# A change to a kernel

A Trainium2 kernel in raw Bass. Each change is traced through the code before it is run; then its result is given, and at the end why.

## The inputs

From the reference program:

~~~python
kernel_name = 'mk_decoder_postln_d1_seqx_r4_547b1c'
~~~

The reference program's inputs, by name, type and shape:

~~~text
x: float32 [2, 1024, 256]
ctx_1024: float32 [2, 77, 256]
mask_1x1xSxS2_ff0: float32 [1, 1, 1024, 77]
L0_attn_norm1_w: float32 [256]
L0_attn_norm2_w: float32 [256]
L0_attn_g_wq: float32 [256, 256]
L0_attn_g_kv_down: float32 [256, 64]
L0_attn_g_k_up: float32 [64, 64]
L0_attn_g_v_up: float32 [64, 64]
L0_attn_g_wo: float32 [256, 256]
L0_attn_l_wq: float32 [256, 256]
L0_attn_l_wk: float32 [256, 64]
L0_attn_l_wv: float32 [256, 64]
L0_attn_l_wo: float32 [256, 256]
L0_xattn_Wq: float32 [256, 256]
L0_xattn_bq: float32 [256]
L0_xattn_Wk: float32 [256, 256]
L0_xattn_bk: float32 [256]
L0_xattn_Wv: float32 [256, 256]
L0_xattn_bv: float32 [256]
L0_xattn_Wo: float32 [256, 256]
L0_xattn_bo: float32 [256]
L0_ffn_router_w: float32 [8, 256]
L0_ffn_gate_w: float32 [8, 1024, 256]
L0_ffn_up_w: float32 [8, 1024, 256]
L0_ffn_down_w: float32 [8, 256, 1024]
~~~

## The kernel

This version passes the check below. Parts that the changes do not touch are left out, as marked.

~~~python
from contextlib import ExitStack
import numpy as np
import concourse.bass as bass
from concourse import mybir
P = 128
NB, S, D = 2, 1024, 256
T = NB * S
NT = T // P
TB = S // P
DC = D // P
H, G, HD = 16, 4, 16
HG = H // G
LAT = 64
WIN = 64
U = 4
NI = NT // U
XB = U // 2
QKV = (H + 2 * G) * HD
QKH = H + G
VW = 3 * HD + 1
BG = NB * G
EPS_RMS, EPS_LN = 1e-6, 1e-5
SCALE = float(HD) ** -0.5
HIDE = -30000.0
F32, F32R = mybir.dt.float32, mybir.dt.float32r
BF16, F16 = mybir.dt.bfloat16, mybir.dt.float16
ALU = mybir.AluOpType
ACT = mybir.ActivationFunctionType
AX = mybir.AxisListType
ds = bass.ds
GLOBAL_UNITS = [(q, k) for q in range(TB) for k in range(q + 1)]
GLOBAL_STEPS = [[(q, k, P) for q, k in GLOBAL_UNITS[n:n + 2]] for n in range(0, len(GLOBAL_UNITS), 2)]
LOCAL_STEPS = [[(q, q, P)] + [(q, q - 1, WIN)] * (q > 0) for q in range(TB)]
STEPS = [GLOBAL_STEPS, LOCAL_STEPS]
DONE = [[max(n for n, step in enumerate(steps) if step[-1][0] >= q and step[0][0] <= q) for q in range(TB)]
        for steps in STEPS]
BASE = [0, BG * len(GLOBAL_STEPS)]
SLOTS = 3
REUSE = [[next(d for d in range(1, 9) if (n - d) % len(steps) % SLOTS == n % SLOTS) for n in range(len(steps))]
         for steps in STEPS]
CL = 77
CH = H // 2
CS = 2 * U
FMAX = float(np.finfo(np.float32).max)
E, FI = 8, 1024
FC = FI // P
FP = FC // 2
BLK = 256
BA = BLK // P
NBLK = (2 * T + E * (BLK - 1)) // BLK
NJ = T // BLK
THIRD = DC * FI
START = 5
def build_decoder(nc, x, wq0, kvdT, kvup, wo0, wq1, wk1, wv1, wo1, n1, n2, rope, tri,
                  ctxT, mask, xwq, xwk, xwv, xwo, xbq, xbk, xbv, xbo, router, experts, small, out):
    ctx = ExitStack()
    with ctx:
        def sb(name, shape, dt=F32):
            return ctx.enter_context(nc.sbuf_tensor(name, shape, dt))
        def sem(name):
            return ctx.enter_context(nc.semaphore(name))
        X = sb("X", [P, NT, D])
        tri_sb = sb("tri_sb", [P, 4, P])
        identF = tri_sb[:, 3, :]
# ... lines 65 to 68 left out
        ST = sb("ST", [P, NT, 6])
        MV = sb("MV", [P, NT, 2])
        EB = sb("EB", [P, NBLK], mybir.dt.int32)
        SLOT = sb("SLOT", [P, 2, NT], mybir.dt.uint32)
        CO = sb("CO", [P, 2, NT])
        ONES = sb("ONES", [P, P])
        middle = ExitStack()
        def mb(name, shape, dt=F32):
            return middle.enter_context(nc.sbuf_tensor(name, shape, dt))
        ssq = mb("ssq", [P, NT])
        XN = mb("XN", [P, U, D])
        XT = mb("XT", [P, U, DC, P])
        WX = mb("WX", [P, 4, DC, D])
        ctx_sb = mb("ctx_sb", [P, DC, NB * CL])
        xb = mb("xb", [P, 2, DC])
        BV = mb("BV", [CL, D])
        BO = mb("BO", [P, D])
        KZ = mb("KZ", [P, NB, DC, CH, CL])
        VX = mb("VX", [CL, NB, H, HD + 1])
        MF = mb("MF", [P, NT, CL])
        RW = mb("RW", [P, DC, E])
        LG = mb("LG", [P, NT, E])
        early = ExitStack()
        def eb(name, shape, dt=F32):
            return early.enter_context(nc.sbuf_tensor(name, shape, dt))
        OA = eb("OA", [P, NT, D])
        W = [eb(f"W{l}", [P, DC, QKV]) for l in range(2)]
        WO = [eb(f"WO{l}", [P, DC, D]) for l in range(2)]
# ... lines 97 to 103 left out
        KB = eb("KB", [P, DC, NB * CL])
        RSF = eb("RSF", [P, SLOTS * 1024])
        RS = RSF[:, 0:2 * U * QKH * HD].rearrange("p (a u n) -> p a u n", a=2, u=U)
        RAW, SQ = RS[:, 0], RS[:, 1]
# ... lines 108 to 112 left out
        RQ = eb("RQ", [P, U * H, HD])
        RK = eb("RK", [P, U * G, HD])
        QS = eb("QS", [P, U * H, 4, HD], F16)
        KS = eb("KS", [P, U * G, 8, HD], F16)
        QT = eb("QT", [P, H // 2, T], F16)
        KT = eb("KT", [P, 2 * G, T], F16)
        VA = eb("VA", [P, NT * G, HD])
        VL1, VL2 = (r[:].rearrange("p u n -> p (u n)")[:, 0:NT * G * HD].rearrange("p (n d) -> p n d", d=HD) for r in (R1, R2))
        VS = eb("VS", [P, NT * G, VW], BF16)
        PF = RSF[:].rearrange("p (s n) -> p s n", s=SLOTS)
        PL = QS[:].rearrange("p n c d -> p (n c d)")[:, 0:SLOTS * 1024].rearrange("p (s n) -> p s n", s=SLOTS)
        OS = eb("OS", [P, 2, HG, HD])
        OR = eb("OR", [P, 2, HG, 1])
        early.close()
        cross = ExitStack()
        def cb(name, shape, dt=F32):
            return cross.enter_context(nc.sbuf_tensor(name, shape, dt))
        XM = cb("XM", [P, DC, U * P])
        QC = cb("QC", [P, DC, U * P])
        CLG = cb("CLG", [P, 2, CH, CL])
        CMX = cb("CMX", [P, 2, CH, 1])
        CPX = cb("CPX", [P, 2, CH, CL])
        CPT = cb("CPT", [CL, CH, P])
        CR = cb("CR", [P, 2, CH, 1])
        OX = cb("OX", [P, U, D])
# ... lines 138 to 141 left out
        SW = cb("SW", [P, NT, 2 * E])
        TOT = cb("TOT", [P, NT, 2 * E])
        GTJ = cb("GTJ", [P, E, NJ])
        LEB = cb("LEB", [P, NBLK, E])
        EBF = cb("EBF", [P, NBLK])
        POSF = cb("POSF", [P, 2, NT])
        cross.close()
        middle.close()
        RAWW = sb("RAWW", [P, 3, THIRD])
        WH = [sb(f"WH{a}", [P, 3, THIRD], F32R) for a in range(2)]
        WL = [sb(f"WL{a}", [P, 3, THIRD], F32R) for a in range(2)]
        XR = sb("XR", [P, 2, BA, D])
        XH = [sb(f"XH{a}", [P, DC, BLK], F32R) for a in range(2)]
        XL = [sb(f"XL{a}", [P, DC, BLK], F32R) for a in range(2)]
        SG = sb("SG", [P, 2, 2, BLK])
        HF = sb("HF", [P, 2, 2, BLK])
        HH = [sb(f"HH{a}", [P, FC, BLK], F32R) for a in range(2)]
        HL = [sb(f"HL{a}", [P, FC, BLK], F32R) for a in range(2)]
        EO = sb("EO", [P, 2, BA, D])
        YB = RAWW[:].rearrange("p w n -> p (w n)")[:, 0:2 * 2 * U * D].rearrange("p (s k u d) -> p s k u d", s=2, k=2, u=U)
        XG = nc.dram_tensor("XG", [NBLK * BLK, D], F32).ap()
        YG = nc.dram_tensor("YG", [NBLK * BLK, D], F32).ap()
        PS = ctx.enter_context(nc.psum_tensor("PS", [P, 8, 512], F32))
# ... lines 165 to 179 left out
        s_xn = sem("s_xn")
        s_xt = sem("s_xt")
        s_xte = sem("s_xte")
# ... lines 183 to 211 left out
        s_xb = sem("s_xb")
        s_cq = sem("s_cq")
        s_cqe = sem("s_cqe")
        s_cs = sem("s_cs")
        s_clog = sem("s_clog")
        s_cmax = sem("s_cmax")
        s_csub = sem("s_csub")
        s_cexp = sem("s_cexp")
        s_cpt = sem("s_cpt")
        s_cpe = sem("s_cpe")
        s_cpv = sem("s_cpv")
        s_crec = sem("s_crec")
        s_con = sem("s_con")
        s_cwo = sem("s_cwo")
        s_cres = sem("s_cres")
# ... lines 227 to 256 left out
        NLOAD = 12 * 16
        NCLOAD = 13 * 16
        NSHARES = 19
        NROUTE = 51
        KZf = KZ[:].rearrange("p b c h k -> p (b c h k)")
        VXf = VX[:].rearrange("k b h d -> k (b h d)")
# ... lines 263 to 266 left out
        before = small_sb[:, 16 + E * NJ + NBLK:]
        NDVE = 5
        NVS = 5
# ... lines 270 to 308 left out
            def load_block(m, par):
                e = sp.value_load(EB[0:1, ds(m, 1)], min_val=0, max_val=E - 1)
                for w in range(3):
                    sp.wait_ge(s_wlo, START + m * 3 + w - 2)
                    sp.dma_start(RAWW[:, w, :], experts[ds(e, 1), :, w * THIRD:(w + 1) * THIRD]
                                 .rearrange("a p n -> p (a n)")).then_inc(s_wl[w], 16)
                sp.wait_ge(s_bt, START + m - 1)
                sp.dma_start(XR[:, par], XG[ds(m * BLK, BLK), :].rearrange("(a p) d -> p a d", p=P)).then_inc(s_xbl[par], 16)
# ... lines 317 to 327 left out
        def _(pool):
# ... lines 329 to 339 left out
            def rotate_and_stack(l, i):
# ... lines 341 to 353 left out
                k2 = KS[:].rearrange("p n (r c) d -> p n r (c d)", r=4)
                pool.tensor_copy(k2[:, :, 1:4, :], k2[:, :, 0:1, :].to_broadcast([P, U * G, 3, 2 * HD])).then_inc(s_stack, 1)
            def split_values(l):
                part = [VS[:, :, c * HD:(c + 1) * HD] for c in range(3)]
                pool.wait_ge(s_split, START + (l + 1) * NI)
                pool.tensor_copy(part[0], VA[:]).then_inc(s_vs, 1)
                pool.wait_ge(s_vs, l * NVS + 1)
                pool.tensor_tensor(VL1, VA[:], part[0], ALU.subtract).then_inc(s_vs, 1)
                pool.wait_ge(s_vs, l * NVS + 2)
                pool.tensor_copy(part[1], VL1).then_inc(s_vs, 1)
                pool.wait_ge(s_vs, l * NVS + 3)
                pool.tensor_tensor(VL2, VL1, part[1], ALU.subtract).then_inc(s_vs, 1)
                pool.wait_ge(s_vs, l * NVS + 4)
                pool.tensor_copy(part[2], VL2).then_inc(s_vs, 1)
            def low_parts(l, it):
                for n, step in enumerate(STEPS[l]):
                    at = BASE[l] + it * len(STEPS[l]) + n
                    cut, cols = low_share(step)
                    pool.wait_ge(s_exp, START + at + 1)
                    pool.wait_ge(s_pv, START + at - REUSE[l][n] + 1)
                    pf = PF[:, n % SLOTS, cut:cols]
                    pool.tensor_tensor(PL[:, n % SLOTS, cut:cols], pf, high_part(pf), ALU.subtract).then_inc(s_lowp, 1)
            for l in range(2):
                with pool.Fori(0, NI) as i:
# ... lines 378 to 382 left out
                with pool.Fori(0, NI) as i:
                    pool.wait_ge(s_xt, START + ((2 * l + 1) * NI + i) * XB)
                    pool.tensor_copy(XN[:], OA[:, ds(i * U, U), :]).then_inc(s_xn, 1)
            pool.sem_inc(s_xb, START)
            with pool.Fori(0, NI) as i:
                pool.wait_ge(s_xn, START + 4 * NI + i + 1)
                pool.tensor_tensor(X[:, ds(i * U, U), :], XN[:], BO[:].unsqueeze(1).to_broadcast([P, U, D]),
                                   ALU.add).then_inc(s_xb, 1)
# ... lines 391 to 397 left out
            def store_block(m, par):
                pool.wait_ge(s_eo, START + m + 1)
                pool.dma_start(YG[ds(m * BLK, BLK), :].rearrange("(a p) d -> p a d", p=P), EO[:, par]).then_inc(s_yg, 16)
                pool.wait_ge(s_yg, 16 * m + 16)
                pool.sem_inc(s_eof, 1)
# ... lines 403 to 416 left out
        def _(act):
# ... lines 418 to 426 left out
            def squares(n, i):
                act.wait_ge(s_ssq, START + n)
                act.activation(RAW.rearrange("p u n -> p (u n)")[:, 0:U * D],
                               X[:, ds(i * U, U), :].rearrange("p u n -> p (u n)"), ACT.Square).then_inc(s_square, 1)
            def tiles_out(k, i):
                for v in range(XB):
                    act.wait_ge(s_xt, START + (k * NI + i) * XB + v + 1)
                    act.copy(XT[:, 2 * v:2 * v + 2].rearrange("p u c n -> p (u c n)"), PS[:, v, :]).then_inc(s_xte, 1)
            def project(l, i):
                n = l * NI + i
                tiles_out(2 * l, i)
                for u in range(U):
                    act.wait_ge(s_proj, START + n * U + u + 1)
                    if u == 0:
                        act.wait_ge(s_split, START + n)
                    act.copy(RAW[:, u, :], ps_p[:, u, 0:QKH * HD])
                    act.copy(VA[:, ds((i * U + u) * G, G), :], ps_p[:, u, QKH * HD:QKV])
                    act.activation(SQ[:, u, :], ps_p[:, u, 0:QKH * HD], ACT.Square).then_inc(s_raw, 1)
                act.wait_ge(s_hss, START + n + 1)
                act.activation(sr[:], ss[:], ACT.Sqrt, bias=eps[:, 0:1], scale=1.0 / HD).then_inc(s_hroot, 1)
            def stacks_out(l, i):
                for u in range(U):
                    act.wait_ge(s_qkt, START + (l * NI + i) * U + u + 1)
                    act.copy(QT[:, :, ds((i * U + u) * P, P)], ps_q).then_inc(s_qe, 1)
            def exponentials(l, it):
                for n, step in enumerate(STEPS[l]):
                    at = BASE[l] + it * len(STEPS[l]) + n
                    cols = sum(HG * w for _, _, w in step)
                    act.wait_ge(s_score, START + at + 1)
                    act.wait_ge(s_pv, START + at - REUSE[l][n] + 1)
                    act.activation(PF[:, n % SLOTS, 0:cols], ps_s[:, n % SLOTS, 0:cols], ACT.Exp, scale=SCALE).then_inc(s_exp, 1)
            act.wait_ge(s_const, 1)
            act.wait_ge(s_loadx, 16 * NI)
            with act.Fori(0, NI) as i:
                squares(i, i)
            for l in range(2):
                act.wait_ge(s_ssq, START + (l + 1) * NI)
                act.activation(root[:], ssq[:], ACT.Sqrt, bias=eps[:, 0:1], scale=1.0 / D).then_inc(s_root, 1)
                project(l, 0)
                with act.Fori(1, NI) as i:
# ... lines 467 to 479 left out
            def roots(n):
                act.wait_ge(s_mv, n)
                act.activation(root[:], MV[:, :, 1], ACT.Sqrt, bias=eps[:, 1:2]).then_inc(s_root, 1)
            def chunks_out(n):
                for v in range(XB):
                    act.wait_ge(s_xt, START + n * XB + v + 1)
                    act.copy(XM[:].rearrange("p c (u n) -> p u c n", u=U)[:, 2 * v:2 * v + 2],
                             PS[:, v, :].rearrange("p (u c n) -> p u c n", u=2, c=DC)).then_inc(s_xte, 1)
            roots(1)
            with act.Fori(0, NI) as i:
                chunks_out(4 * NI + i * 2)
                for o in range(DC):
                    act.wait_ge(s_cq, START + i * DC + o + 1)
                    act.activation(QC[:, o, :], PS[:, 2 + o, :], ACT.Identity, bias=xb[:, 0, o:o + 1]).then_inc(s_cqe, 1)
                for m in range(CS):
                    at = i * CS + m
                    act.wait_ge(s_csub, START + at + 1)
                    act.wait_ge(s_cpt, START + at - 1)
                    act.activation(CPX[:, m % 2], CLG[:, m % 2], ACT.Exp).then_inc(s_cexp, 1)
                    act.wait_ge(s_cpt, START + at + 1)
                    act.copy(CPT[:].rearrange("k h n -> k (h n)"), PS[0:CL, 0:2, :].rearrange("k a n -> k (a n)")).then_inc(s_cpe, 1)
                n = 4 * NI + i * 2 + 1
                for v in range(XB):
                    act.wait_ge(s_xt, START + n * XB + v + 1)
                    act.copy(XT[:, 2 * v:2 * v + 2].rearrange("p u c n -> p (u c n)"), PS[:, v, :]).then_inc(s_xte, 1)
            roots(2)
            with act.Fori(0, NI) as i:
                tiles_out(6, i)
                act.wait_ge(s_rl, START + i + 1)
                act.copy(LG[:, ds(i * U, U), :], PS[:, 2, 0:U * E].rearrange("p (u e) -> p u e", e=E)).then_inc(s_rle, 1)
            act.wait_ge(s_route, 12)
            act.activation(rc["e"][:], rc["d"][:], ACT.Exp).then_inc(s_gap, 1)
            def high_weights(m, par, w):
                act.wait_ge(s_wl[w], 16 * m + 16)
                if w == 0:
                    act.wait_ge(s_gu, START + (m - 1) * FP)
                if w == 2:
                    act.wait_ge(s_down, START + m - 1)
                act.copy(WH[par][:, w, :], RAWW[:, w, :]).then_inc(s_wh, 1)
            def high_rows(m, par):
                act.wait_ge(s_bt, START + m + 1)
                act.copy(XH[par][:].rearrange("p c n -> p (c n)"), PS[:, 7, :]).then_inc(s_bh, 1)
            def expert_block(m, par, first=False, last=False):
                for q in range(FP):
                    at = m * FP + q
# ... lines 525 to 532 left out
                    if q == 0:
                        act.wait_ge(s_down, START + m - 1)
                    act.copy(HH[par][:, 2 * q:2 * q + 2, :], HF[:, q % 2]).then_inc(s_hh, 1)
                    if q == 2 and not last:
                        high_rows(m + 1, 1 - par)
            def block_out(m, par):
                act.wait_ge(s_down, START + m + 1)
                act.wait_ge(s_eof, START + m - 1)
                act.copy(EO[:, par].rearrange("p a d -> p (a d)"), PS[:, 4 + par, :]).then_inc(s_eo, 1)
# ... lines 542 to 553 left out
        def _(dve):
# ... lines 555 to 567 left out
            def sums(n, i):
                dve.wait_ge(s_square, START + n + 1)
                dve.tensor_reduce(ssq[:, ds(i * U, U)], RAW.rearrange("p u n -> p (u n)")[:, 0:U * D]
                                  .rearrange("p (u n) -> p u n", u=U), AX.X, ALU.add).then_inc(s_ssq, 1)
            def normalise(l, i):
                dve.wait_ge(s_xt, START + (2 * l * NI + i) * XB)
                dve.tensor_tensor(XN[:], X[:, ds(i * U, U), :],
                                  rstd[:, ds(i * U, U)].unsqueeze(2).to_broadcast([P, U, D]), ALU.mult).then_inc(s_xn, 1)
# ... lines 576 to 596 left out
            def split(l, i):
                n = l * NI + i
                step = START + n * NDVE
                dve.wait_ge(s_qkt, START + n * U)
                dve.wait_ge(s_dve, step + 4)
                dve.tensor_copy(QS[:, :, 0, :], RQ[:])
                dve.tensor_copy(KS[:, :, 0, :], RK[:]).then_inc(s_dve, 1)
                dve.wait_ge(s_dve, step + 5)
                dve.tensor_tensor(QS[:, :, 2, :], RQ[:], QS[:, :, 0, :], ALU.subtract)
                dve.tensor_tensor(KS[:, :, 1, :], RK[:], KS[:, :, 0, :], ALU.subtract).then_inc(s_split, 1)
            def stacks_out(l, i):
                k4 = KT[:].rearrange("p (g e) t -> p g e t", e=2)
                for u in range(U):
                    t = ds((i * U + u) * P, P)
                    dve.wait_ge(s_qkt, START + (l * NI + i) * U + u + 1)
                    dve.tensor_copy(k4[0:64, :, 0, t], ps_k[0:64])
                    dve.tensor_copy(k4[64:P, :, 1, t], ps_k[64:P]).then_inc(s_ke, 1)
# ... lines 614 to 626 left out
            def finish(l, it, q):
                a, k = q % 2, l * BG * TB + it * TB + q
                dve.wait_ge(s_pv, START + BASE[l] + it * len(STEPS[l]) + DONE[l][q] + 1)
                dve.reciprocal(OR[:, a], ps_o[:, a, :, 3 * HD:VW])
                dve.tensor_reduce(OS[:, a], ps_o[:, a, :, 0:3 * HD].rearrange("p h (c d) -> p h d c", c=3),
                                  AX.X, ALU.add).then_inc(s_osum, 1)
                dve.wait_ge(s_osum, START + k + 1)
                dve.tensor_tensor(OA[:, ds(it // G * TB + q, 1), ds(it % G * (HG * HD), HG * HD)]
                                  .rearrange("p a (h d) -> p (a h) d", h=HG),
                                  OS[:, a], OR[:, a].to_broadcast([P, HG, HD]), ALU.mult).then_inc(s_on, 1)
# ... lines 637 to 664 left out
            for l in range(2):
# ... lines 666 to 683 left out
                with dve.Fori(0, NI) as i:
                    dve.wait_ge(s_oproj, START + (l * NI + i) * U + U)
                    xs = X[:, ds(i * U, U), :]
                    dve.tensor_tensor(xs, xs, ps_p[:, :, 0:D], ALU.add).then_inc(s_res, 1)
                    if l == 0:
                        sums(i + NI, i)
            def means(n):
                dve.wait_ge(s_stat, n * NI)
                for t in range(NT):
                    last = dve.bn_aggr(MV[:, t, :], ST[:, t, :])
                last.then_inc(s_mv, 1)
                dve.wait_ge(s_root, START + 2 + n)
                dve.reciprocal(rstd[:], root[:]).then_inc(s_rstd, 1)
                dve.wait_ge(s_rstd, START + 2 + n)
                dve.wait_ge(s_mv, n)
            def rows(dst, i, u):
                t = i * U + u
                return dve.tensor_scalar(dst, X[:, ds(t, 1), :].rearrange("p a d -> p (a d)"),
                                         MV[:, ds(t, 1), 0], rstd[:, ds(t, 1)], ALU.subtract, ALU.mult)
            def statistics(i):
                for u in range(U):
                    last = dve.bn_stats(ST[:, ds(i * U + u, 1), :].rearrange("p a s -> p (a s)"),
                                        X[:, ds(i * U + u, 1), :].rearrange("p a d -> p (a d)"))
                last.then_inc(s_stat, 1)
            dve.wait_ge(s_x0, 16 * NI)
            dve.wait_ge(s_res, START + 2 * NI)
            with dve.Fori(0, NI) as i:
                xs = X[:, ds(i * U, U), :]
                dve.tensor_tensor(xs, xs, OA[:, ds(i * U, U), :], ALU.add).then_inc(s_bn, 1)
                dve.wait_ge(s_bn, START + i + 1)
                statistics(i)
            means(1)
            with dve.Fori(0, NI) as i:
                dve.wait_ge(s_xt, START + (4 * NI + i * 2) * XB)
                for u in range(U):
                    last = rows(XN[:, u, :], i, u)
                last.then_inc(s_xn, 1)
                def normalise_step(m):
                    u, o, a = m // DC, m % DC, m % 2
                    at = i * CS + m
                    dve.wait_ge(s_cpv, START + at + 1)
                    ps = PS[:, 2 + o, 0:CH * (HD + 1)].rearrange("p (h d) -> p h d", h=CH)
                    dve.reciprocal(CR[:, a], ps[:, :, HD:HD + 1]).then_inc(s_crec, 1)
                    dve.wait_ge(s_crec, START + at + 1)
                    dve.tensor_tensor(OX[:, u, o * P:(o + 1) * P].rearrange("p (h d) -> p h d", h=CH),
                                      ps[:, :, 0:HD], CR[:, a].to_broadcast([P, CH, HD]), ALU.mult).then_inc(s_con, 1)
                for m in range(CS):
                    u, o, a = m // DC, m % DC, m % 2
                    at = i * CS + m
                    dve.wait_ge(s_cs, START + at + 1)
                    dve.wait_ge(s_cexp, START + at - 1)
                    ps = PS[:, 4 + 2 * a:6 + 2 * a, 0:CH // 2 * CL].rearrange("p b (h k) -> p b h k", h=CH // 2)
                    lg = CLG[:, a].rearrange("p (b h) k -> p b h k", b=2)
                    mf = MF[:, ds(i * U + u, 1), :]
                    dve.tensor_tensor(lg, ps, mf.unsqueeze(1).to_broadcast([P, 2, CH // 2, CL]), ALU.subtract).then_inc(s_clog, 1)
                    dve.wait_ge(s_clog, START + at + 1)
                    dve.tensor_reduce(CMX[:, a], CLG[:, a], AX.X, ALU.max).then_inc(s_cmax, 1)
                    dve.wait_ge(s_cmax, START + at + 1)
                    dve.tensor_tensor(CLG[:, a], CLG[:, a], CMX[:, a].to_broadcast([P, CH, CL]), ALU.subtract).then_inc(s_csub, 1)
                    if m:
                        normalise_step(m - 1)
                normalise_step(CS - 1)
                dve.wait_ge(s_cwo, START + i * XB + XB)
                dve.wait_ge(s_xb, START + i + 1)
                xs = X[:, ds(i * U, U), :]
                dve.tensor_tensor(xs, xs, PS[:, 2:4, :].rearrange("p b (u d) -> p (b u) d", u=2), ALU.add).then_inc(s_cres, 1)
                dve.wait_ge(s_cres, START + i + 1)
                statistics(i)
            means(2)
            with dve.Fori(0, NI) as i:
                dve.wait_ge(s_xt, START + (6 * NI + i) * XB)
                for u in range(U):
                    rows(XN[:, u, :], i, u)
                    last = rows(X[:, ds(i * U + u, 1), :].rearrange("p a d -> p (a d)"), i, u)
                last.then_inc(s_xn, 1)
            count = [0]
            def then(ins):
                count[0] += 1
                ins.then_inc(s_route, 1)
                dve.wait_ge(s_route, count[0])
# ... lines 764 to 828 left out
            def low_weights(m, par, w):
                dve.wait_ge(s_wh, START + m * 3 + w + 1)
                if w == 2:
                    dve.wait_ge(s_down, START + m - 1)
                dve.tensor_tensor(WL[par][:, w, :], RAWW[:, w, :], WH[par][:, w, :].bitcast(F32), ALU.subtract).then_inc(s_wlo, 1)
            def low_rows(m, par):
                dve.wait_ge(s_bh, START + m + 1)
                dve.tensor_tensor(XL[par][:].rearrange("p c n -> p (c n)"), PS[:, 7, :],
                                  XH[par][:].rearrange("p c n -> p (c n)").bitcast(F32), ALU.subtract).then_inc(s_bl, 1)
# ... lines 838 to 878 left out
        def _(pe):
# ... lines 880 to 902 left out
            def transposes(k, i):
                pe.wait_ge(s_xn, START + k * NI + i + 1)
                transpose_group(k * NI + i, XN)
            def transpose_group(n, rows):
                pe.wait_ge(s_xte, START + n * XB)
                for v in range(XB):
                    for u in (2 * v, 2 * v + 1):
                        for c in range(DC):
                            last = pe.transpose(ps_x[:, u, c * P:(c + 1) * P], rows[:, u, c * P:(c + 1) * P], identF)
                    last.then_inc(s_xt, 1)
            def products(k, i, w, cols, s_done, done, s_free, free):
                for u in range(U):
                    if u % 2 == 0:
                        pe.wait_ge(s_xte, START + (k * NI + i) * XB + u // 2 + 1)
                    if u == 0:
                        pe.wait_ge(s_free, START + free)
                    for c in range(DC):
                        last = pe.matmul(ps_p[:, u, 0:cols], XT[:, u, c, :], w[:, c, 0:cols],
                                         start=(c == 0), stop=(c == DC - 1))
                    last.then_inc(s_done, 1)
            def stack_transposes(l, i):
                n = l * NI + i
                pe.wait_ge(s_stack, START + n + 1)
                for u in range(U):
                    pe.wait_ge(s_qe, START + n * U + u)
                    pe.wait_ge(s_ke, START + n * U + u)
                    for h in range(H // 2):
                        pe.transpose(ps_q[:, h, :], QS2[:, u * H // 2 + h, :], identH[:])
                    for g in range(G):
                        last = pe.transpose(ps_k[:, g, :], KS2[:, u * G + g, :], identH[:])
                    last.then_inc(s_qkt, 1)
# ... lines 934 to 949 left out
            def values(l, it, n):
# ... lines 951 to 969 left out
                last.then_inc(s_pv, 1)
            def attend(l, it, last=False):
                for n in range(len(STEPS[l])):
                    if n + 2 < len(STEPS[l]):
                        scores(l, it, n + 2)
                    elif not last:
                        scores(l, it + 1, n + 2 - len(STEPS[l]))
                    values(l, it, n)
            def head_column(h, w):
                return ((h % 2) * 2 + h // 2) * w
# ... lines 980 to 982 left out
                def project(i):
                    transposes(2 * l, i)
                    products(2 * l, i, W[l], QKV, s_proj, None, s_raw, (l * NI + i) * U)
# ... lines 986 to 1001 left out
            def cross_scores(b, at, m):
                u, o, a = m // DC, m % DC, m % 2
                if m < DC:
                    pe.wait_ge(s_cqe, START + (b * (NI // NB) + at) * DC + o + 1)
                n = (b * (NI // NB) + at) * CS + m
                pe.wait_ge(s_clog, START + n - 1)
                for j in range(2):
                    w = CH // 2 * CL
                    last = pe.matmul(PS[:, 4 + 2 * a + j, 0:w], QC[:, o, u * P:(u + 1) * P],
                                     KZf[:, ds(((b * DC + o) * 2 + j) * w, w)], start=True, stop=True)
                last.then_inc(s_cs, 1)
            def cross_values(b, at, m):
                o, a = m % DC, m % 2
                n = (b * (NI // NB) + at) * CS + m
                pe.wait_ge(s_cexp, START + n + 1)
                for h in range(CH):
                    last = pe.transpose(PS[0:CL, h // 4, (h % 4) * P:(h % 4 + 1) * P], CPX[:, a, h, :], identF)
                last.then_inc(s_cpt, 1)
                pe.wait_ge(s_cpe, START + n + 1)
                pe.wait_ge(s_con, START + n - 1)
                for h in range(CH):
                    last = pe.matmul(PS[:, 2 + o, h * (HD + 1):(h + 1) * (HD + 1)], CPT[:, h, :],
                                     VXf[:, ds(((b * H) + o * CH + h) * (HD + 1), HD + 1)], start=True, stop=True)
                last.then_inc(s_cpv, 1)
            pe.wait_ge(s_ckz, 1)
            with pe.Fori(0, NB) as b:
                with pe.Fori(0, NI // NB) as gi:
                    i = b * (NI // NB) + gi
                    pe.wait_ge(s_xn, START + 4 * NI + i + 1)
                    transpose_group(4 * NI + i * 2, XN)
                    pe.wait_ge(s_xte, START + (4 * NI + i * 2 + 1) * XB)
                    pe.wait_ge(s_cres, START + i)
                    for o in range(DC):
                        for c in range(DC):
                            last = pe.matmul(PS[:, 2 + o, :], WX[:, 0, c, o * P:(o + 1) * P], XM[:, c, :],
                                             start=(c == 0), stop=(c == DC - 1))
                        last.then_inc(s_cq, 1)
                    for m in range(CS):
                        cross_scores(b, gi, m)
                        if m:
                            cross_values(b, gi, m - 1)
                    cross_values(b, gi, CS - 1)
                    pe.wait_ge(s_con, START + i * CS + CS)
                    transpose_group(4 * NI + i * 2 + 1, OX)
                    for u in range(U):
                        if u % 2 == 0:
                            pe.wait_ge(s_xte, START + (4 * NI + i * 2 + 1) * XB + u // 2 + 1)
                        for c in range(DC):
                            last = pe.matmul(PS[:, 2 + u // 2, (u % 2) * D:(u % 2 + 1) * D], XT[:, u, c, :], WX[:, 3, c, :],
                                             start=(c == 0), stop=(c == DC - 1))
                        if u % 2:
                            last.then_inc(s_cwo, 1)
            with pe.Fori(0, NI) as i:
                pe.wait_ge(s_xn, START + 5 * NI + i + 1)
                transpose_group(6 * NI + i, XN)
                pe.wait_ge(s_xte, START + (6 * NI + i + 1) * XB)
                pe.wait_ge(s_rle, START + i)
                for u in range(U):
# ... lines 1060 to 1064 left out
            pe.matmul(PS[:, 3, 0:NT * 2 * E], ONES[:], SW[:].rearrange("p t e -> p (t e)"), start=True, stop=True)
            pe.matmul(PS[:, 4, 0:NT * E], before, SW[:, :, 0:E], start=True, stop=True).then_inc(s_tot, 1)
            def three(into, hs, ls, hm, lm, start, stop):
                pe.matmul(into, hs, hm, start=start, stop=False, skip_group_check=True)
                pe.matmul(into, hs, lm, start=False, stop=False, skip_group_check=True)
                return pe.matmul(into, ls, hm, start=False, stop=stop, skip_group_check=True)
            def block_rows_in(m, par, half):
                pe.wait_ge(s_xbl[par], 16 * half + 16)
                pe.wait_ge(s_bl, START + m)
                for c in range(DC):
                    for a in range(BA):
                        last = pe.transpose(PS[:, 7, (c * BA + a) * P:(c * BA + a + 1) * P],
                                            XR[:, par, a, c * P:(c + 1) * P], identF)
                last.then_inc(s_bt, 1)
            def down(m, par):
                pe.wait_ge(s_hl, START + m * FP + FP)
                pe.wait_ge(s_wlo, START + m * 3 + 3)
                pe.wait_ge(s_eo, START + m - 1)
                for a in range(BA):
                    for f in range(FC):
                        last = three(PS[:, 4 + par, a * D:(a + 1) * D],
                                     HH[par][:, f, a * P:(a + 1) * P], HL[par][:, f, a * P:(a + 1) * P],
                                     WH[par][:, 2, f * D:(f + 1) * D], WL[par][:, 2, f * D:(f + 1) * D],
                                     start=(a == 0 and f == 0), stop=(f == FC - 1))
                last.then_inc(s_down, 1)
# ... lines 1090 to 1115 left out
def low_share(step):
    cols = sum(HG * w for _, _, w in step)
    return cols * 5 // 8, cols
def high_part(a):
    return a.bitcast(BF16).rearrange("p (n two) -> p n two", two=2)[:, :, 1]
def constants():
    f = np.float32
    rope = np.zeros((P, 2, 2, NT, HD), f)
    for l, base in enumerate((1000000.0, 10000.0)):
# ... lines 1125 to 1127 left out
        both = np.stack([np.repeat(c, 2, 1), np.stack([-s, s], -1).reshape(S, HD)])
        both = np.tile(both.reshape(2, TB, P, HD), (1, NB, 1, 1))
# ... lines 1130 to 1133 left out
    small[:, 16:16 + E * NJ] = np.tile(np.arange(NJ) * BLK, E)
# ... lines 1135 to 1143 left out
_OUT = (NB, S, D)
def kernel(**inputs):
# ... lines 1146 to 1169 left out
    args = [nc.dram_tensor(n, v.shape, _mybir.dt.from_np(v.dtype), kind="ExternalInput").ap() for n, v in arrays.items()]
    args.append(nc.dram_tensor("out_0", (T, D), F32, kind="ExternalOutput").ap())
# ... lines 1172 to 1175 left out
~~~

## The check

Each version is built for the chip and then run in the instruction-level simulator with its race detector on. The run must end, and the outputs must be finite and agree with the reference within bounds. A version can fail by a data race, a semaphore race, a deadlock, NaN or inf, wrong values, a read of memory that it has not written, or a refusal by the build. The simulator fills memory that was never written with NaN and refuses most reads of bytes that still belong to an earlier tile. The race detector takes semaphore waits and drains, with what follows from them, as order. Queue order serves between TensorE's matmuls and transposes, except in the row-tile case below; on another engine it does not order a compute instruction's write after an earlier compute instruction's read, whatever the distance. It also counts as data races, when nothing orders them, two engines on one PSUM bank and 32-partition quadrant, reads included; two matmuls from different row tiles of one tiling mode into one bank and quadrant; and two Pool instructions in which different Q7 cores both read or both write the same 16 partitions, the cores being counted from each operand's start partition. A wait on an engine's compute instruction covers its earlier compute instructions. Most reads of SBUF or PSUM bytes last written under another tensor's name are refused, padding included.

## Change 1, to the kernel above

~~~diff
--- before.py
+++ after.py
@@ -41,6 +41,8 @@
 CL = 77
 CH = H // 2
 CS = 2 * U
+CLS = 4
+LATE = 3
 FMAX = float(np.finfo(np.float32).max)
 E, FI = 8, 1024
 FC = FI // P
@@ -50,7 +52,7 @@
 NBLK = (2 * T + E * (BLK - 1)) // BLK
 NJ = T // BLK
 THIRD = DC * FI
-START = 5
+START = CS + 1
 def build_decoder(nc, x, wq0, kvdT, kvup, wo0, wq1, wk1, wv1, wo1, n1, n2, rope, tri,
                   ctxT, mask, xwq, xwk, xwv, xwo, xbq, xbk, xbv, xbo, router, experts, small, out):
     ctx = ExitStack()
@@ -127,14 +129,16 @@
         cross = ExitStack()
         def cb(name, shape, dt=F32):
             return cross.enter_context(nc.sbuf_tensor(name, shape, dt))
-        XM = cb("XM", [P, DC, U * P])
-        QC = cb("QC", [P, DC, U * P])
-        CLG = cb("CLG", [P, 2, CH, CL])
+        XS = cb("XS", [P, 2, U, D])
+        XM = cb("XM", [P, 2, DC, U * P])
+        QC = cb("QC", [P, DC, T])
+        QG = cb("QG", [P, DC, U * P])
+        CLG = cb("CLG", [P, CLS, CH, CL])
         CMX = cb("CMX", [P, 2, CH, 1])
         CPX = cb("CPX", [P, 2, CH, CL])
         CPT = cb("CPT", [CL, CH, P])
         CR = cb("CR", [P, 2, CH, 1])
-        OX = cb("OX", [P, U, D])
+        OX = cb("OX", [P, NT, D])
         rt = {n: cb(f"rt_{n}", [P, NT, E]) for n in
               ("eq1", "code1", "one1", "left", "eq2", "code2", "one2", "w1", "w2", "pfa", "pfb", "slot", "t1", "t2")}
         rc = {n: cb(f"rc_{n}", [P, NT]) for n in ("m1", "i1", "m2", "i2", "d", "e", "den", "r", "p2")}
@@ -212,6 +216,8 @@
         s_xb = sem("s_xb")
         s_cq = sem("s_cq")
         s_cqe = sem("s_cqe")
+        s_qg = sem("s_qg")
+        s_ostage = sem("s_ostage")
         s_cs = sem("s_cs")
         s_clog = sem("s_clog")
         s_cmax = sem("s_cmax")
@@ -384,10 +390,25 @@
                     pool.wait_ge(s_xt, START + ((2 * l + 1) * NI + i) * XB)
                     pool.tensor_copy(XN[:], OA[:, ds(i * U, U), :]).then_inc(s_xn, 1)
             pool.sem_inc(s_xb, START)
+            pool.sem_inc(s_qg, START)
+            pool.sem_inc(s_ostage, START)
+            with pool.Fori(0, NI // 2) as j:
+                for a in range(2):
+                    i = j * 2 + a
+                    pool.wait_ge(s_xn, START + 4 * NI + i + 1)
+                    pool.tensor_tensor(X[:, ds(i * U, U), :], XS[:, a], BO[:].unsqueeze(1).to_broadcast([P, U, D]),
+                                       ALU.add).then_inc(s_xb, 1)
+            pool.wait_ge(s_cqe, START + NI * DC)
             with pool.Fori(0, NI) as i:
-                pool.wait_ge(s_xn, START + 4 * NI + i + 1)
-                pool.tensor_tensor(X[:, ds(i * U, U), :], XN[:], BO[:].unsqueeze(1).to_broadcast([P, U, D]),
-                                   ALU.add).then_inc(s_xb, 1)
+                for u in range(U):
+                    pool.wait_ge(s_cs, START + (i - 1) * CS + (u + 1) * DC)
+                    pool.tensor_copy(QG[:, :, u * P:(u + 1) * P], QC[:, :, ds((i * U + u) * P, P)]).then_inc(s_qg, 1)
+            with pool.Fori(0, NI // 2) as j:
+                for a in range(2):
+                    i = j * 2 + a
+                    pool.wait_ge(s_con, START + (i + 1) * CS)
+                    pool.wait_ge(s_xt, START + (5 * NI + i - 1) * XB)
+                    pool.tensor_copy(XS[:, a], OX[:, ds(i * U, U), :]).then_inc(s_ostage, 1)
             pool.wait_ge(s_route, NROUTE)
             pool.wait_ge(s_clear, 16 * (NBLK))
             for k in range(2):
@@ -480,28 +501,38 @@
             def roots(n):
                 act.wait_ge(s_mv, n)
                 act.activation(root[:], MV[:, :, 1], ACT.Sqrt, bias=eps[:, 1:2]).then_inc(s_root, 1)
-            def chunks_out(n):
-                for v in range(XB):
-                    act.wait_ge(s_xt, START + n * XB + v + 1)
-                    act.copy(XM[:].rearrange("p c (u n) -> p u c n", u=U)[:, 2 * v:2 * v + 2],
-                             PS[:, v, :].rearrange("p (u c n) -> p u c n", u=2, c=DC)).then_inc(s_xte, 1)
             roots(1)
-            with act.Fori(0, NI) as i:
-                chunks_out(4 * NI + i * 2)
-                for o in range(DC):
-                    act.wait_ge(s_cq, START + i * DC + o + 1)
-                    act.activation(QC[:, o, :], PS[:, 2 + o, :], ACT.Identity, bias=xb[:, 0, o:o + 1]).then_inc(s_cqe, 1)
+            with act.Fori(0, NI // 2) as j:
+                for a in range(2):
+                    i = j * 2 + a
+                    act.wait_ge(s_cq, START + (i - 1) * DC)
+                    for v in range(XB):
+                        act.wait_ge(s_xt, START + (4 * NI + i) * XB + v + 1)
+                        act.copy(XM[:, a].rearrange("p c (u n) -> p u c n", u=U)[:, 2 * v:2 * v + 2],
+                                 PS[:, v, :].rearrange("p (u c n) -> p u c n", u=2, c=DC)).then_inc(s_xte, 1)
+                    for o in range(DC):
+                        act.wait_ge(s_cq, START + i * DC + o + 1)
+                        act.activation(QC[:, o, ds(i * (U * P), U * P)], PS[:, 2 + o, :], ACT.Identity,
+                                       bias=xb[:, 0, o:o + 1]).then_inc(s_cqe, 1)
+            def transposed_out(at):
+                act.wait_ge(s_cpt, START + at + 1)
+                act.copy(CPT[:].rearrange("k h n -> k (h n)"), PS[0:CL, 0:2, :].rearrange("k a n -> k (a n)")).then_inc(s_cpe, 1)
+            def cross_group(i, first=False):
                 for m in range(CS):
                     at = i * CS + m
+                    if not (first and m < LATE - 1):
+                        transposed_out(at - LATE + 1)
                     act.wait_ge(s_csub, START + at + 1)
                     act.wait_ge(s_cpt, START + at - 1)
-                    act.activation(CPX[:, m % 2], CLG[:, m % 2], ACT.Exp).then_inc(s_cexp, 1)
-                    act.wait_ge(s_cpt, START + at + 1)
-                    act.copy(CPT[:].rearrange("k h n -> k (h n)"), PS[0:CL, 0:2, :].rearrange("k a n -> k (a n)")).then_inc(s_cpe, 1)
-                n = 4 * NI + i * 2 + 1
-                for v in range(XB):
-                    act.wait_ge(s_xt, START + n * XB + v + 1)
-                    act.copy(XT[:, 2 * v:2 * v + 2].rearrange("p u c n -> p (u c n)"), PS[:, v, :]).then_inc(s_xte, 1)
+                    act.activation(CPX[:, m % 2], CLG[:, m % CLS], ACT.Exp).then_inc(s_cexp, 1)
+            nc.scalar.preload_act_table(ACT.Exp)
+            cross_group(0, first=True)
+            with act.Fori(1, NI) as i:
+                cross_group(i)
+            for m in range(LATE - 1):
+                transposed_out(NI * CS - LATE + 1 + m)
+            with act.Fori(0, NI) as i:
+                tiles_out(5, i)
             roots(2)
             with act.Fori(0, NI) as i:
                 tiles_out(6, i)
@@ -713,42 +744,55 @@
                 dve.wait_ge(s_bn, START + i + 1)
                 statistics(i)
             means(1)
-            with dve.Fori(0, NI) as i:
-                dve.wait_ge(s_xt, START + (4 * NI + i * 2) * XB)
-                for u in range(U):
-                    last = rows(XN[:, u, :], i, u)
-                last.then_inc(s_xn, 1)
-                def normalise_step(m):
-                    u, o, a = m // DC, m % DC, m % 2
-                    at = i * CS + m
-                    dve.wait_ge(s_cpv, START + at + 1)
-                    ps = PS[:, 2 + o, 0:CH * (HD + 1)].rearrange("p (h d) -> p h d", h=CH)
-                    dve.reciprocal(CR[:, a], ps[:, :, HD:HD + 1]).then_inc(s_crec, 1)
-                    dve.wait_ge(s_crec, START + at + 1)
-                    dve.tensor_tensor(OX[:, u, o * P:(o + 1) * P].rearrange("p (h d) -> p h d", h=CH),
-                                      ps[:, :, 0:HD], CR[:, a].to_broadcast([P, CH, HD]), ALU.mult).then_inc(s_con, 1)
+            with dve.Fori(0, NI // 2) as j:
+                for a in range(2):
+                    i = j * 2 + a
+                    dve.wait_ge(s_xt, START + (4 * NI + i - 1) * XB)
+                    dve.wait_ge(s_xb, START + i - 1)
+                    for u in range(U):
+                        last = rows(XS[:, a, u, :], i, u)
+                    last.then_inc(s_xn, 1)
+            def logits(i, m):
+                u, a, c, at = m // DC, m % 2, m % CLS, i * CS + m
+                dve.wait_ge(s_cs, START + at + 1)
+                dve.wait_ge(s_cexp, START + at - CLS + 1)
+                ps = PS[:, 4 + 2 * a:6 + 2 * a, 0:CH // 2 * CL].rearrange("p b (h k) -> p b h k", h=CH // 2)
+                lg = CLG[:, c].rearrange("p (b h) k -> p b h k", b=2)
+                mf = MF[:, ds(i * U + u, 1), :]
+                dve.tensor_tensor(lg, ps, mf.unsqueeze(1).to_broadcast([P, 2, CH // 2, CL]), ALU.subtract).then_inc(s_clog, 1)
+                dve.wait_ge(s_clog, START + at + 1)
+                dve.tensor_reduce(CMX[:, a], CLG[:, c], AX.X, ALU.max).then_inc(s_cmax, 1)
+                dve.wait_ge(s_cmax, START + at + 1)
+                dve.tensor_tensor(CLG[:, c], CLG[:, c], CMX[:, a].to_broadcast([P, CH, CL]), ALU.subtract).then_inc(s_csub, 1)
+            def normalise_step(i, m):
+                u, o, a, at = m // DC, m % DC, m % 2, i * CS + m
+                dve.wait_ge(s_cpv, START + at + 1)
+                ps = PS[:, 2 + o, 0:CH * (HD + 1)].rearrange("p (h d) -> p h d", h=CH)
+                dve.reciprocal(CR[:, a], ps[:, :, HD:HD + 1]).then_inc(s_crec, 1)
+                dve.wait_ge(s_crec, START + at + 1)
+                dve.tensor_tensor(OX[:, ds(i * U + u, 1), o * P:(o + 1) * P].rearrange("p a (h d) -> p (a h) d", h=CH),
+                                  ps[:, :, 0:HD], CR[:, a].to_broadcast([P, CH, HD]), ALU.mult).then_inc(s_con, 1)
+            def cross_group(i, first=False):
                 for m in range(CS):
-                    u, o, a = m // DC, m % DC, m % 2
-                    at = i * CS + m
-                    dve.wait_ge(s_cs, START + at + 1)
-                    dve.wait_ge(s_cexp, START + at - 1)
-                    ps = PS[:, 4 + 2 * a:6 + 2 * a, 0:CH // 2 * CL].rearrange("p b (h k) -> p b h k", h=CH // 2)
-                    lg = CLG[:, a].rearrange("p (b h) k -> p b h k", b=2)
-                    mf = MF[:, ds(i * U + u, 1), :]
-                    dve.tensor_tensor(lg, ps, mf.unsqueeze(1).to_broadcast([P, 2, CH // 2, CL]), ALU.subtract).then_inc(s_clog, 1)
-                    dve.wait_ge(s_clog, START + at + 1)
-                    dve.tensor_reduce(CMX[:, a], CLG[:, a], AX.X, ALU.max).then_inc(s_cmax, 1)
-                    dve.wait_ge(s_cmax, START + at + 1)
-                    dve.tensor_tensor(CLG[:, a], CLG[:, a], CMX[:, a].to_broadcast([P, CH, CL]), ALU.subtract).then_inc(s_csub, 1)
-                    if m:
-                        normalise_step(m - 1)
-                normalise_step(CS - 1)
-                dve.wait_ge(s_cwo, START + i * XB + XB)
-                dve.wait_ge(s_xb, START + i + 1)
-                xs = X[:, ds(i * U, U), :]
-                dve.tensor_tensor(xs, xs, PS[:, 2:4, :].rearrange("p b (u d) -> p (b u) d", u=2), ALU.add).then_inc(s_cres, 1)
-                dve.wait_ge(s_cres, START + i + 1)
-                statistics(i)
+                    logits(i, m)
+                    if m >= LATE:
+                        normalise_step(i, m - LATE)
+                    elif not first:
+                        normalise_step(i - 1, m - LATE + CS)
+            cross_group(0, first=True)
+            with dve.Fori(1, NI) as i:
+                cross_group(i)
+            for m in range(CS - LATE, CS):
+                normalise_step(NI - 1, m)
+            with dve.Fori(0, NI // 2) as j:
+                for a in range(2):
+                    i = j * 2 + a
+                    dve.wait_ge(s_cwo, START + i * XB + XB)
+                    xs = X[:, ds(i * U, U), :]
+                    dve.tensor_tensor(xs, xs, PS[:, 2 + 2 * a:4 + 2 * a, :].rearrange("p b (u d) -> p (b u) d", u=2),
+                                      ALU.add).then_inc(s_cres, 1)
+                    dve.wait_ge(s_cres, START + i + 1)
+                    statistics(i)
             means(2)
             with dve.Fori(0, NI) as i:
                 dve.wait_ge(s_xt, START + (6 * NI + i) * XB)
@@ -999,55 +1043,72 @@
                 with pe.Fori(0, NI) as i:
                     transposes(2 * l + 1, i)
                     products(2 * l + 1, i, WO[l], D, s_oproj, None, s_res, l * NI + i)
-            def cross_scores(b, at, m):
-                u, o, a = m // DC, m % DC, m % 2
-                if m < DC:
-                    pe.wait_ge(s_cqe, START + (b * (NI // NB) + at) * DC + o + 1)
-                n = (b * (NI // NB) + at) * CS + m
+            def cross_scores(i, m):
+                u, o, a, n = m // DC, m % DC, m % 2, i * CS + m
+                if o == 0:
+                    pe.wait_ge(s_qg, START + i * U + u + 1)
                 pe.wait_ge(s_clog, START + n - 1)
                 for j in range(2):
                     w = CH // 2 * CL
-                    last = pe.matmul(PS[:, 4 + 2 * a + j, 0:w], QC[:, o, u * P:(u + 1) * P],
-                                     KZf[:, ds(((b * DC + o) * 2 + j) * w, w)], start=True, stop=True)
+                    last = pe.matmul(PS[:, 4 + 2 * a + j, 0:w], QG[:, o, u * P:(u + 1) * P],
+                                     KZf[:, ds(((i // (NI // NB) * DC + o) * 2 + j) * w, w)], start=True, stop=True)
                 last.then_inc(s_cs, 1)
-            def cross_values(b, at, m):
-                o, a = m % DC, m % 2
-                n = (b * (NI // NB) + at) * CS + m
+            def cross_transposes(i, m):
+                n = i * CS + m
                 pe.wait_ge(s_cexp, START + n + 1)
                 for h in range(CH):
-                    last = pe.transpose(PS[0:CL, h // 4, (h % 4) * P:(h % 4 + 1) * P], CPX[:, a, h, :], identF)
+                    last = pe.transpose(PS[0:CL, h // 4, (h % 4) * P:(h % 4 + 1) * P], CPX[:, m % 2, h, :], identF)
                 last.then_inc(s_cpt, 1)
+            def cross_values(i, m):
+                o, n = m % DC, i * CS + m
                 pe.wait_ge(s_cpe, START + n + 1)
                 pe.wait_ge(s_con, START + n - 1)
                 for h in range(CH):
                     last = pe.matmul(PS[:, 2 + o, h * (HD + 1):(h + 1) * (HD + 1)], CPT[:, h, :],
-                                     VXf[:, ds(((b * H) + o * CH + h) * (HD + 1), HD + 1)], start=True, stop=True)
+                                     VXf[:, ds((i // (NI // NB) * H + o * CH + h) * (HD + 1), HD + 1)], start=True, stop=True)
                 last.then_inc(s_cpv, 1)
+            def cross_group(i, first=False):
+                for m in range(CS):
+                    if m >= LATE:
+                        cross_transposes(i, m - LATE)
+                    elif not first:
+                        cross_transposes(i - 1, m - LATE + CS)
+                    cross_scores(i, m)
+                    if m >= LATE:
+                        cross_values(i, m - LATE)
+                    elif not first:
+                        cross_values(i - 1, m - LATE + CS)
             pe.wait_ge(s_ckz, 1)
-            with pe.Fori(0, NB) as b:
-                with pe.Fori(0, NI // NB) as gi:
-                    i = b * (NI // NB) + gi
+            with pe.Fori(0, NI // 2) as j:
+                for a in range(2):
+                    i = j * 2 + a
                     pe.wait_ge(s_xn, START + 4 * NI + i + 1)
-                    transpose_group(4 * NI + i * 2, XN)
-                    pe.wait_ge(s_xte, START + (4 * NI + i * 2 + 1) * XB)
-                    pe.wait_ge(s_cres, START + i)
+                    transpose_group(4 * NI + i, XS[:, a])
+                    pe.wait_ge(s_xte, START + (4 * NI + i + 1) * XB)
                     for o in range(DC):
+                        pe.wait_ge(s_cqe, START + (i - 1) * DC + o + 1)
                         for c in range(DC):
-                            last = pe.matmul(PS[:, 2 + o, :], WX[:, 0, c, o * P:(o + 1) * P], XM[:, c, :],
+                            last = pe.matmul(PS[:, 2 + o, :], WX[:, 0, c, o * P:(o + 1) * P], XM[:, a, c, :],
                                              start=(c == 0), stop=(c == DC - 1))
                         last.then_inc(s_cq, 1)
-                    for m in range(CS):
-                        cross_scores(b, gi, m)
-                        if m:
-                            cross_values(b, gi, m - 1)
-                    cross_values(b, gi, CS - 1)
-                    pe.wait_ge(s_con, START + i * CS + CS)
-                    transpose_group(4 * NI + i * 2 + 1, OX)
+            cross_group(0, first=True)
+            with pe.Fori(1, NI) as i:
+                cross_group(i)
+            for m in range(CS - LATE, CS):
+                cross_transposes(NI - 1, m)
+                cross_values(NI - 1, m)
+            pe.wait_ge(s_con, START + NI * CS)
+            with pe.Fori(0, NI // 2) as j:
+                for a in range(2):
+                    i = j * 2 + a
+                    pe.wait_ge(s_ostage, START + i + 1)
+                    transpose_group(5 * NI + i, XS[:, a])
+                    pe.wait_ge(s_cres, START + i - 1)
                     for u in range(U):
                         if u % 2 == 0:
-                            pe.wait_ge(s_xte, START + (4 * NI + i * 2 + 1) * XB + u // 2 + 1)
+                            pe.wait_ge(s_xte, START + (5 * NI + i) * XB + u // 2 + 1)
                         for c in range(DC):
-                            last = pe.matmul(PS[:, 2 + u // 2, (u % 2) * D:(u % 2 + 1) * D], XT[:, u, c, :], WX[:, 3, c, :],
+                            last = pe.matmul(PS[:, 2 + 2 * a + u // 2, (u % 2) * D:(u % 2 + 1) * D], XT[:, u, c, :], WX[:, 3, c, :],
                                              start=(c == 0), stop=(c == DC - 1))
                         if u % 2:
                             last.then_inc(s_cwo, 1)
~~~

### Trace

**Step 1. The diff in order.**
- Constants: CLS=4, LATE=3; START goes from 5 to CS+1=9.
- Cross buffers: new XS (2 slots) and QG; XM gets 2 slots, QC holds all T, CLG 4 slots, OX all NT.
- Semaphores: s_qg and s_ostage are new.
- Pool: the X+BO loop reads XS; new QC→QG and OX→XS copies.
- ACT: phases split into XM/QC, exponentials with late CPT copies, then `tiles_out(5, i)`.
- DVE: split into rows to XS, logits with normalise 3 steps late, residual on banks 2+2a..3+2a.
- PE: query phase (banks 0-3), attention phase (banks 0-7), output phase (banks 0-5).

Numbers: NI=4, U=4, XB=2, DC=2, CS=8, so `at` runs 0..31.

**Step 2. START and the new semaphores.** The lowest Pool wait counted from START is `START + (i - 1) * CS + (u + 1) * DC`: 9-8+2=3 at i=0, u=0, so no target is negative. `s_cq` at i=0 is 7, `s_cexp` 6, `s_cres` 8. Pool itself raises s_qg and s_ostage by START before its own counted increments, as for s_xb. The START increments of the other semaphores are in left-out lines.

**Step 3. Space and overlay.** In bytes per partition: XS 8192, XM 8192, QC 16384, QG 4096, CLG 9856, CMX 64, CPX 4928, CPT 4096, CR 64, OX 16384, together 72256. The routing tensors printed add about 11 KB. The early set holds QT and KT alone at 65536 plus OA 16384, RSF 12288, QS 8192 and more, so the printed early tensors exceed the cross set and the peak does not rise.

XS and XM lie on OA. Does a DVE write of XS race its own earlier read of OA? `dve.wait_ge(s_bn, START + i + 1)` follows each read, so completion is waited. Pool's last OA copy precedes the transposes and products behind `s_oproj`, which DVE waited on. QC, QG, CLG and OX cover W, WO, KB and other attention buffers; their writers follow s_xn, s_cq and `pe.wait_ge(s_ckz, 1)`, behind that same work.

At the far end the middle set is about 37.3 KB, so routing tensors now fall under WL[1] (98304..122880) rather than mostly WH[1]. WL writes are DVE's, after its routing and after ACT's s_wh. The routing lines are partly left out. The printed XS, QC and OX readers finish before the last s_ostage, which PE and then DVE wait behind.

**Step 4. Query phase.** i=0: DVE writes XS[0], s_xn reaches 9+17; PE transposes group 16, ACT fills XM[0], PE fills banks 2 and 3, ACT writes QC.
i=2: reuse of XS[0] waits `s_xt, START + (4 * NI + i - 1) * XB` = 9+34, meaning groups through 17 evaluate as count 34; group 16, the old reader of XS[0], ends at 34. ✓. `s_xb` START+1 means Pool's add 0 is done. XM[0] waits s_cq START+2, the products of i=0. Bank 2+o waits `s_cqe, START + (i - 1) * DC + o + 1`, the evacuation from i=1.
i=3 is alike.

Correction to the wording above: count 34 means groups 0..16 are done, which is exactly what the slot needs.

**Step 5. QG.** Pool starts after all QC writes (START+8). For i=1, u=0 it overwrites columns 0..127 once s_cs is START+2, that is scores 0 and 1, the readers of tile 0. PE needs `s_qg` START+5 for the new tile. For i=3, u=3 it needs START+24, the end of group 2. The bytes are written before each read. All are SBUF operands, legal for Pool; the Trainium skill's PSUM page forbids GpSimd only PSUM.

**Step 6. Attention order, for deadlock.** PE step n: transposes n-3, scores n, values n-3. ACT step n: CPT copy n-2, exp n. DVE step n: logits n, normalise n-3.
Take n=5. PE transposes 2 need exp 2 (ACT step 2); scores 5 need clog 3; values 2 need CPT copy 2 (ACT step 4) and con 0 (DVE step 3). ACT step 5 needs cpt 3, at the head of PE step 6, whose need is exp 3. DVE logits 5 need exp 1; normalise 2 needs values 2. Every dependency points backwards along a finished step, except ACT's cpt 3, which PE reaches without ACT step 5. No cycle.
n=8: `i - 1, m - LATE + CS` gives step 5 of group 0. ✓
Tail: ACT step 31 waits cpt 29, produced first in PE's tail; then exp 31; then copies 30 and 31 serve PE's remaining pairs. DVE normalises 29, 30, 31. Counts close at 32.

**Step 7. Slots in attention.**
- CLG[c]: logits n waits `START + at - CLS + 1`, exp n-4. ✓
- CMX[a]: the old wait on exp n-2 is gone. Does reduce n race the read by subtract n-2? `dve.wait_ge(s_clog, START + at + 1)` awaits logits n, a DVE instruction later than subtract n-2, and covers it.
- CR[a]: in the tail, normalise 30 waits s_crec of 30, later than the multiply of 29; normalise 31's reciprocal is therefore after multiply 29.
- CPX: exp n waits cpt n-2. ✓
- CPT: the copy of n waits transposes n, which PE issues after values n-1. By the Trainium skill's TensorE page, matmuls complete in program order, so the old reads are over.

**Step 8. PSUM in attention.** Banks 0/1: the next transposes follow values, which waited s_cpe. Banks 2/3: values n wait con n-2, the last reader of that bank; the first values follow s_qg, hence all QC evacuations. Banks 4-7: scores n wait clog n-2. DVE on bank 2+o and PE on the other never share one; ACT reads only 0/1. This meets the skill's PSUM rule of guarding by bank and quadrant.

**Step 9. Output phase.** Pool XS[0] at i=0 waits `s_xt` START+38, group 18, its last PE reader; i=1 waits 40, group 19. Pool's own adds read the same slots: do they remain unordered against the write? The s_qg copies come after the adds, PE waits on them, and s_con returns to Pool from behind that work. Closed.
i=2 waits s_xt START+42, group 20, after the i=0 transposes. PE waits s_ostage i+1. Banks 2+2a..3+2a wait `s_cres, START + i - 1`, the residual of i-2; at i=0 and 1 the waits on all s_con cover DVE's readers, logits included. XT is rewritten only after transposes that follow the previous products.
DVE lost its `s_xb` wait, but s_cwo implies s_ostage, which follows every Pool add to X.

**Step 10. Later counts and forms.** s_xt groups are 16..19 and 20..23, s_xn ends at 5*NI, so groups 6*NI+i and s_xn 5*NI+i+1 still fit. `i // (NI // NB)` gives 0,0,1,1, matching the former b; register division already appears in `finish` as `it // G`. `preload_act_table` has no printed definition; nothing shown makes it fail.

**Step 11. Weighing.** No fault was found. The riskiest access is reduce's rewrite of CMX[a] after the exp n-2 wait went; the own-engine s_clog wait closes it. Next is Pool's restaging of XS, closed by s_xt and the s_qg-to-s_con chain. Residual doubt rests on the left-out routing and loading lines. The forecast is a pass.

Verdict before the run: it passes the check (chance of passing: 83 in 100).

### Result

The version passed the check.

## Why change 1 passed

A near version failed with a data race:

~~~text
PsumBankConflict: PSUM bank conflict (core 0): PE WRITE(PS) and the earlier DVE READ(PS) both use PSUM bank 2, partitions 0-31, and nothing orders them: the earlier instruction is DVE instruction #991 and engine PE is only synchronized with DVE instructions through #989.
Prior Instruction I-3796 : DVE TensorTensor wait:S[s_crec]>=40 out=[dt.float32@OX_set+3840:[[4096, 128], [1, 128]]] in=[dt.float32@PS_set+1024:[[4096, 128], [17, 8], [1, 16]], dt.float32@CR_set:[[16, 128], [1, 8], [0, 16]]] op=AluOpType.mult  update:S[s_con]++1
[cut]
~~~

From that version to this one:

~~~diff
--- before.py
+++ after.py
@@ -1098,4 +1098,5 @@
                 cross_transposes(NI - 1, m)
                 cross_values(NI - 1, m)
+            pe.wait_ge(s_con, START + NI * CS)
             with pe.Fori(0, NI // 2) as j:
                 for a in range(2):
~~~

The place most likely to break is the entry to the output phase. Its first products, at a=0, write banks 2 and 3, which `normalise_step` reads on DVE. PE's own last wait there, `pe.wait_ge(s_con, START + n - 1)` at n=31, proves only normalises 0..29. `s_ostage` for i=0 needs just `START + (i + 1) * CS`, which is group 0. `s_cres` at `START + i - 1` asks nothing of i=0. Normalises 30 (bank 2) and 31 (bank 3) are therefore still open.

`pe.wait_ge(s_con, START + NI * CS)` demands 9+32=41, all 32 multiplies. The last of those follows every logits step on DVE, so banks 4 and 5 are covered for i=1.

The near version lacks exactly that line. Its message names the pair: a DVE multiply with `S[s_crec]>=40`, that is 9+30+1, step 30. It reads `PS_set+1024`, bank 2, and writes `OX_set+3840`, tile 15. PE was synchronized only through #989, and the multiply is #991.

The deciding rule, two engines on one bank and quadrant need an order, stands in the message and on the Trainium skill's PSUM page. That page reports `PSUM_COLLISION` and wrong reads for such overlap on trn2; this kernel on a chip is not run.

The trace in hindsight. The forecast was right. Step 9 decided it: "the waits on all s_con cover DVE's readers, logits included".

Step 4, "groups through 17 evaluate as count 34", is false: (4*4+2-1)*2=34 proves groups 0..16, as the step then corrects. Step 3, "The printed XS, QC and OX readers finish before the last s_ostage", is false for XS: at i=3 `transpose_group(5 * NI + i, XS[:, a])` waits for that last count and reads XS after it. By step 3's layout XS lies under WH[0], which ACT writes, and ACT's `tiles_out(5, i)` waits for those transposes through s_xt. Step 6, "Every dependency points backwards along a finished step, except", is false: logits 5 also waits for scores 5 of the same step, and exp 5 for subtract 5. These form a chain PE, DVE, ACT, so its "No cycle" stands.

Steps 2, 3 and 10 rested partly on left-out lines: the START increments, routing and `preload_act_table`. The pass settles those doubts for the simulator only.

To carry over. When a pipelined loop normalises several steps late and the next phase reuses its PSUM banks, count what the producer's last wait proves and check that the phase's entry waits for the remaining readers too.
